# A change to a kernel

A Trainium2 kernel in Tile. Each change is traced through the code before it is run; then its result is given, and at the end why.

## The inputs

The reference program's inputs, by name, type and shape:

~~~text
x: float32 [8, 64, 64, 256]
L0_conv_w_qkv: float32 [256, 512]
L0_conv_b_qkv: float32 [512]
L0_conv_dw_kernel: float32 [3, 3, 256, 1]
L0_conv_dw_bias: float32 [256]
L0_conv_w_out: float32 [256, 256]
L0_conv_b_out: float32 [256]
L1_conv_wf: float32 [256, 32]
L1_conv_bf: float32 [32]
L1_conv_uf: float32 [1, 32]
L1_conv_wg: float32 [256, 32]
L1_conv_bg: float32 [32]
L1_conv_ug: float32 [1, 32]
L1_conv_wh: float32 [256, 32]
L1_conv_bh: float32 [32]
L1_conv_uh: float32 [1, 32]
L1_conv_wv: float32 [32, 256]
L1_conv_bv: float32 [256]
L1_conv_uv: float32 [1, 256]
L1_conv_gamma: float32 [1]
~~~

## The kernel

This version passes the check below. Parts that the changes do not touch are left out, as marked.

~~~python
from collections import defaultdict, deque
from contextlib import ExitStack
from functools import cache, partial
from types import SimpleNamespace
import concourse.bass as bass
import concourse.tile as tile
from concourse import mybir
from concourse._compat import with_exitstack
from concourse.masks import make_identity
F32 = mybir.dt.float32
I32 = mybir.dt.int32
AF = mybir.ActivationFunctionType
ALU = mybir.AluOpType
AX = mybir.AxisListType
P = 128
C = 256
H = W = 64
N = H * W
TB = 512
NB = N // TB
D = 32
NQ = P // D
L2_EPS = 1e-12
SUM_MAX, SUM_MIN = 1e20, 1e-20
def quad(r):
    return slice(r * D, (r + 1) * D)
HALVES = 2
QH = 5
AHEAD = 32
HV = (3, 6)
SCORES, VALUES, PROD, TURN, DRAIN = 0.96, 0.88, 0.86, 0.65, 0.11
EXP, EVICT, COPY, VIEW = 1.8, 0.62, 0.52, 0.42
ADD, NORM, SWISH, TAP, CONTEXT = 2.36, 2.5, 1.15, 0.77, 1.85
PE_LAG, LAG = 0.28, 0.1
SHUFFLE, LOAD, HALO = 8.0, 4.5, 2.6
class Task:
    def __init__(self, pieces, due=0, needs=(), after=(), ready=0, bank=False):
        self.pieces, self.due, self.ready = deque(pieces), due, ready
        self.needs, self.after, self.bank = list(needs), list(after), bank
        self.done, self.end, self.first = False, 0.0, None
    def begin(self):
        return max((n.end for n in self.needs), default=0.0)
    def work(self, engine):
        return sum(d for _, chain in self.pieces for e, d in chain if e == engine)
class Flow:
    def __init__(self):
        self.t = 0
        self.clock = dict(pe=0.0, act=0.0, dve=0.0)
        self.lanes = dict(pe=[], turn=[], act=[], dve=[], sp=[])
        self.open = None
        self.held = None
        self.exp_end = 0.0
    def add(self, lane, *args, **kw):
        task = Task(*args, **kw)
        task.lane = lane
        self.lanes[lane].append(task)
        return task
    def run(self, task):
        fn, chain = task.pieces.popleft()
        fn()
        now = task.begin()
        if task.lane == "sp":
            now = max(now, self.clock["pe"])
        for engine, took in chain:
            if engine in self.clock:
                now = max(now, self.clock[engine])
                self.clock[engine] = now + took
            now += took + (PE_LAG if engine == "pe" else LAG)
        task.end = now
        if task.bank:
            self.open = task if task.pieces else None
        if not task.pieces:
            task.done = True
            self.lanes[task.lane].remove(task)
    def require(self, *tasks):
        for task in tasks:
            while not task.done:
                self.require(*task.needs, *task.after)
                self.run(task)
    def waiting(self, lane):
        return [
            k
            for k in self.lanes[lane]
            if self.t >= k.ready
            and all(n.done for n in k.needs)
            and all(n.done for n in k.after)
            and (not k.bank or self.open in (None, k))
        ]
    def fill_pe(self, late):
        limit = self.exp_end + LAG - DRAIN
        begun = self.clock["pe"]
        while True:
            now = self.clock["pe"]
            tasks = [k for k in self.waiting("pe") if k.begin() <= now + 0.1]
            if not tasks:
                return
            if now == begun:
                total, rate = 0.0, 0.0
                soon = [k for k in self.lanes["pe"] + self.lanes["turn"] if k.due < self.t + AHEAD]
                for k in sorted(soon, key=lambda k: k.due):
                    total += k.work("pe")
                    rate = max(rate, total / max(1, k.due - self.t))
                goal = max(limit, begun + rate)
            for k in sorted(tasks, key=lambda k: (k is not self.open, k.due)):
                chain = dict(k.pieces[0][1])
                if k.due > self.t and "act" in chain:
                    evicted = max(self.clock["act"], now + chain["pe"] + PE_LAG) + chain["act"]
                    if evicted > late:
                        continue
                if now + chain["pe"] / 2 > goal and k.due > self.t:
                    continue
                self.run(k)
                break
            else:
                return
    def fill_act(self, late):
        while True:
            now = self.clock["act"]
            tasks = [
                k for k in self.waiting("act")
                if k.due <= self.t or max(now, k.begin()) + k.pieces[0][1][0][1] <= late
            ]
            if not tasks:
                return
            self.run(min(tasks, key=lambda k: k.due))
    def fill_dve(self):
        until = self.clock["pe"]
        while self.clock["dve"] < until:
            now = self.clock["dve"]
            tasks = self.waiting("dve")
            ready = [k for k in tasks if k.begin() <= now + 0.05]
            if ready:
                self.run(min(ready, key=lambda k: k.due))
                continue
            soon = min(tasks, key=lambda k: k.begin(), default=None)
            if soon is None or soon.begin() >= until:
                return
            self.run(soon)
    def step(self, scores, values):
        c = self.clock
        if scores:
            scores()
            c["pe"] = max(c["pe"] + DRAIN, self.exp_end + LAG) + SCORES
            c["act"] = max(c["act"], c["pe"] + PE_LAG) + EXP
            before, self.exp_end = self.exp_end, c["act"]
        else:
            before = self.exp_end
            c["pe"] = self.exp_end = max(c.values()) + 3.0
        for task in sorted(self.waiting("turn"), key=lambda k: k.due):
            if task.begin() <= c["pe"] + 0.1:
                self.run(task)
        if self.held:
            self.held()
            c["pe"] = max(c["pe"] + DRAIN, before + LAG) + VALUES
        self.held = values
        late = self.exp_end + LAG + DRAIN + SCORES + PE_LAG
        self.fill_act(late - 0.7)
        self.fill_pe(late)
        self.fill_act(late)
        self.fill_dve()
        for task in self.waiting("sp"):
            if task.due <= self.t:
                self.run(task)
        self.t += 1
    def drain(self):
        while any(self.lanes.values()) or self.held:
            self.step(None, None)
def part_of(n, terms):
    w = TB // HALVES
    return n % terms, slice(n // terms * w, (n // terms + 1) * w)
def product(nc, out, lhsT, rhs, start=True, stop=True):
    for r in range(lhsT.shape[1] // D):
        nc.tensor.matmul(out[quad(r), :], lhsT=lhsT[:, quad(r)], rhs=rhs, start=start, stop=stop)
@with_exitstack
def tile_attention_blocks(
    ctx: ExitStack,
    tc: tile.TileContext,
    xT: bass.AP,
    w_qkv: bass.AP,
    b_qkv: bass.AP,
    dw: bass.AP,
    dw_bias: bass.AP,
    w_out: bass.AP,
# ... lines 184 to 192 left out
):
    nc = tc.nc
    B = xT.shape[0]
    PSUM = bass.MemoryType.PSUM
    const = ctx.enter_context(tc.tile_pool(name="const", bufs=1))
    ps_mm = ctx.enter_context(tc.tile_pool(name="ps_mm", bufs=2, space=PSUM))
    def mm_tile(name):
        return ps_mm.tile([P, TB], F32, tag="mm", name=name)
    ident = const.tile([P, P], F32, name="ident")
    make_identity(nc, ident)
    ones = const.tile([P, P], F32, name="ones")
    nc.gpsimd.memset(ones, 1.0)
    wqkv_sb = const.tile([P, 2, 2 * C], F32, name="wqkv_sb")
    nc.sync.dma_start(out=wqkv_sb, in_=w_qkv.rearrange("(k p) m -> p k m", p=P))
    bqkv_sb = const.tile([P, 4], F32, name="bqkv_sb")
    nc.sync.dma_start(out=bqkv_sb, in_=b_qkv)
    dw_sb = const.tile([P, 2, 9], F32, name="dw_sb")
    nc.scalar.dma_start(out=dw_sb, in_=dw)
    nc.vector.tensor_scalar_mul(dw_sb, dw_sb, 1.0 / 6.0)
    dwb_sb = const.tile([P, 2], F32, name="dwb_sb")
    nc.scalar.dma_start(out=dwb_sb, in_=dw_bias)
    wout_sb = const.tile([P, 2, C], F32, name="wout_sb")
    nc.scalar.dma_start(out=wout_sb, in_=w_out.rearrange("(k p) m -> p k m", p=P))
    nc.vector.tensor_scalar_mul(wout_sb, wout_sb, 1.0 / 6.0)
    wcomb = const.tile([P, 2, 3 * D], F32, name="wcomb")
    bcomb = const.tile([P, 2], F32, name="bcomb")
    wv_sb = const.tile([P, NQ, C], F32, name="wv_sb")
    nc.gpsimd.memset(wv_sb, 0.0)
    bias_o = const.tile([P, 2], F32, name="bias_o")
    def second_layer_weights():
        prep_ctx = ExitStack()
        prep = prep_ctx.enter_context(tc.tile_pool(name="prep", bufs=2))
        def rows(ap, n, name):
            t = prep.tile([P, n], F32, name=name, bufs=1)
            nc.scalar.dma_start(out=t, in_=ap.to_broadcast([P, n]))
            return t
# ... lines 229 to 231 left out
        raw = prep.tile([P, 2, 3, D], F32, name="raw", bufs=1)
# ... lines 233 to 236 left out
        bout_c = prep.tile([P, 2], F32, name="bout_c", bufs=1)
        nc.scalar.dma_start(out=bout_c, in_=b_out)
        bv_c = prep.tile([P, 2], F32, name="bv_c", bufs=1)
        nc.scalar.dma_start(out=bv_c, in_=bv)
        b_raw = prep.tile([P, 2], F32, name="b_raw", bufs=1)
        nc.scalar.dma_start(out=b_raw, in_=bfgh)
        wv_raw = prep.tile([P, C], F32, name="wv_raw", bufs=1)
        for r in range(NQ):
            nc.scalar.dma_start(out=wv_raw[quad(r), :], in_=wv)
        def rsqrt_of(total, name):
            t = prep.tile([P, 1], F32, tag="sn_t", name=f"{name}_t")
            nc.vector.tensor_scalar_max(t, total, L2_EPS)
            nc.scalar.activation(t, t, AF.Sqrt)
            r = prep.tile([P, 1], F32, tag="sn_r", name=f"{name}_r")
            nc.vector.reciprocal(r, t)
            return r
        def inv_sigma(name, w3, u_r, kp):
            kc, n = len(w3), w3[0].shape[1]
            prod = prep.tile([P, C], F32, tag="sn_p", name=f"{name}_p")
# ... lines 256 to 258 left out
            a = prep.tile([P, 2], F32, tag="sn_a", name=f"{name}_a")
            nc.vector.tensor_reduce(a[:kp, :kc], pv, AX.X, ALU.add)
            a2 = prep.tile([P, 2], F32, tag="sn_a2", name=f"{name}_a2")
# ... lines 262 to 266 left out
            ss = prep.tile([P, 1], F32, tag="sn_s", name=f"{name}_s")
            nc.vector.tensor_reduce(ss, pa[:, :kc], AX.X, ALU.add)
            ra = rsqrt_of(ss, f"{name}_a")
            va = prep.tile([P, 2], F32, tag="sn_v", name=f"{name}_v")
            nc.vector.tensor_scalar_mul(va[:kp, :kc], a[:kp, :kc], ra[:kp])
            vb = prep.tile([P, 2, P], F32, tag="sn_vb", name=f"{name}_vb")
# ... lines 273 to 279 left out
            bs = prep.tile([P, C], F32, tag="sn_b", name=f"{name}_b")
# ... lines 281 to 286 left out
            sg = prep.tile([P, 1], F32, tag="sn_g", name=f"{name}_g")
            nc.vector.tensor_reduce(sg, prod[:, :n], AX.X, ALU.add)
            inv = prep.tile([P, 1], F32, tag="sn_i", name=f"{name}_i")
# ... lines 290 to 295 left out
        woutT = prep.tile([P, 2, C], F32, name="woutT", bufs=1)
# ... lines 297 to 315 left out
        for z, names in enumerate(((0, 1, 0, 1), (2, 2, 2, 2))):
            for r, name in enumerate(names):
                for k in range(2):
                    nc.tensor.matmul(
                        pb[quad(r), z : z + 1],
                        lhsT=fgh[:, k, quad(name)],
                        rhs=bout_c[:, k : k + 1],
                        start=(k == 0),
# ... lines 324 to 327 left out
        for r in range(NQ):
            nc.vector.tensor_scalar(
                wv_sb[quad(r), r, :], wv_raw[quad(r), :], inv[quad(r)], gam[quad(r)],
                ALU.mult, ALU.mult,
            )
# ... lines 333 to 335 left out
    seen = [const.tile([P, 2 * NB + 2, TB // D], F32, name=f"seen{i}") for i in range(2)]
    for t in seen:
        nc.gpsimd.memset(t, 1.0)
    def attention(images, load_x, out_rows, exact):
        pools = ExitStack()
        sfx = "e" if exact else ""
        out_bufs = 1 if exact else 2
        state = pools.enter_context(tc.tile_pool(name=f"state{sfx}", bufs=1))
        xpool = pools.enter_context(tc.tile_pool(name=f"xpool{sfx}", bufs=2))
        work = pools.enter_context(tc.tile_pool(name=f"work{sfx}", bufs=2))
        dram = pools.enter_context(
            tc.tile_pool(name=f"dram{sfx}", bufs=2, space=bass.MemoryType.DRAM)
        )
        ptp = pools.enter_context(tc.tile_pool(name=f"ptp{sfx}", bufs=3))
        ps_sc = pools.enter_context(tc.tile_pool(name=f"ps_sc{sfx}", bufs=1, space=PSUM))
        ps_av = pools.enter_context(tc.tile_pool(name=f"ps_av{sfx}", bufs=1, space=PSUM))
        qv = state.tile([P, NB, TB], F32, name="qv")
        kv = state.tile([P, NB, TB], F32, name="kv")
        act = [state.tile([P, 2, TB], F32, name=f"act{i}") for i in range(NB)]
        f4 = state.tile([P, N], F32, name="f4")
        gq = state.tile([P, 2, TB], F32, name="gq")
        h_sb = state.tile([P, N // P, D], F32, name="h_sb")
        all_scores = ps_sc.tile([P, NQ, TB], F32, name="s_all")
        def sc_tile(name):
            return all_scores
        def weights_of(sc, name, scale):
            pt = ptp.tile([P, NQ, TB], F32, tag="pt", name=name)
            nc.scalar.activation(pt, sc, AF.Exp, scale=scale)
            return pt
        def reciprocals(pz, rt, name):
            zt = work.tile([P, TB], F32, tag="zt", name=f"zt_{name}", bufs=1)
            nc.vector.transpose(zt, pz)
            z = zt.rearrange("p (b j) -> p b j", j=D)[:, :, 0]
            nc.vector.reciprocal(rt, z)
            rr = work.tile([P, TB], F32, tag="rr", name=f"rr_{name}", bufs=1)
            nc.vector.transpose(
                rr.rearrange("p (b j) -> p b j", j=D),
                rt.unsqueeze(2).to_broadcast([P, TB // D, D]),
            )
            return rr
        def negated_rows(negm, name):
            pm = mm_tile(f"pm_{name}")
            for r in range(NQ):
                for c in range(4):
                    nc.tensor.matmul(
                        pm[r * D : r * D + 1, c * P : (c + 1) * P],
                        lhsT=negm[:, c, r : r + 1],
                        rhs=ident,
                        start=True,
                        stop=True,
                    )
            nm = work.tile([P, TB], F32, tag="nm", name=f"nm_{name}", bufs=1)
            for r in range(NQ):
                row = slice(r * D, r * D + 1)
                nc.vector.tensor_copy(nm[row, :], pm[row, :])
            return nm
        def image(b):
            hv, qh, kh, kn, xt, vs, part = {}, {}, {}, {}, {}, {}, {}
            @cache
            def recs():
                return work.tile(
                    [P, 2 * NB + 2, TB // D], F32, tag="recs", name=f"recs_{b}", bufs=out_bufs
                )
            def note():
                for t, op in zip(seen, (ALU.max, ALU.min)):
                    nc.vector.tensor_tensor(t, t, recs(), op)
            def load(i):
                xt[i] = xpool.tile([P, 2, TB], F32, tag="x", name=f"x_{b}_{i}")
                nc.sync.dma_start(out=xt[i], in_=load_x(b, i))
            def project(i, m, n):
# ... lines 406 to 413 left out
                if n < 2 * HALVES - 1:
                    return
                bias = bqkv_sb[:, m : m + 1]
                if m == 0:
                    qh[i] = work.tile([P, TB], F32, tag="qh", name=f"qh_{b}_{i}", bufs=QH)
# ... lines 419 to 431 left out
                elif m == 2:
                    kh[i] = work.tile([P, TB], F32, tag="kh", name=f"kh_{b}_{i}", bufs=QH)
                    nc.scalar.activation(kh[i], pq, AF.Identity, bias=bias)
                else:
                    kn[i] = work.tile([P, TB], F32, tag="kn", name=f"kn_{b}_{i}", bufs=1)
# ... lines 437 to 443 left out
            def swish(i, half):
                k = (kn if half else kh)[i]
                t = work.tile([P, TB], F32, tag="relu", name=f"kt_{b}_{i}_{half}")
                nc.vector.tensor_scalar(t, k, 3.0, -3.0, ALU.min, ALU.max)
                v = state.tile(
# ... lines 449 to 463 left out
                if i:
                    before = hv[i - 1, half]
                    nc.gpsimd.tensor_copy(before[:, 9, 1 : W + 1], v[:, 1, 1 : W + 1])
                    nc.gpsimd.tensor_copy(v[:, 0, 1 : W + 1], before[:, 8, 1 : W + 1])
            def conv(i, half, taps):
                o = act[i][:, half, :].rearrange("p (r w) -> p r w", w=W)
                for tap in taps:
                    src = hv[i, half][:, tap // 3 : tap // 3 + 8, tap % 3 : tap % 3 + W]
                    wt = dw_sb[:, half, tap : tap + 1]
                    if tap == 0:
                        nc.scalar.activation(
                            o, src, AF.Identity, bias=dwb_sb[:, half : half + 1], scale=wt
                        )
                    else:
                        nc.vector.scalar_tensor_tensor(o, src, wt, o, ALU.mult, ALU.add)
            def sources(kind, i):
                return (qv[:, i, :], kv[:, i, :]) if kind else (qh[i], kh[i])
            def values(kind, i):
                k = sources(kind, i)[1]
                pt = mm_tile(f"pv_{b}_{kind}_{i}")
                for c in range(4):
                    cols = slice(c * P, (c + 1) * P)
                    product(nc, pt[:, cols], k[:, cols], ident)
                vs[kind, i] = work.tile([P, 4, P], F32, tag="vs", name=f"vs_{b}_{kind}_{i}")
                nc.scalar.copy(vs[kind, i], pt.rearrange("p (c d) -> p c d", c=4))
            def window_unit(kind, i):
                nm = f"{b}_{'hv'[kind]}{i}"
                u = {}
                def maxima():
                    q, k = sources(kind, i)
                    negm = work.tile([P, 4, NQ], F32, tag="negm", name=f"negm_{nm}")
                    for c in range(4):
                        sc = sc_tile(f"sm_{nm}_{c}")
                        for r in range(NQ):
                            nc.tensor.matmul(
                                sc[:, r, :], lhsT=q[quad(r), c * P : (c + 1) * P],
                                rhs=k[quad(r), :], start=True, stop=True,
                            )
                        nc.vector.tensor_reduce(negm[:, c, :], sc, AX.X, ALU.max, negate=True)
                    u["nm"] = negated_rows(negm, nm)
                def scores(c):
                    q, k = sources(kind, i)
                    if exact and c == 0:
                        maxima()
                    sc = sc_tile(f"s_{nm}_{c}")
                    for r in range(NQ):
                        nc.tensor.matmul(
                            sc[:, r, :], lhsT=k[quad(r), c * P : (c + 1) * P],
                            rhs=q[quad(r), :], start=True, stop=not exact,
                        )
                        if exact:
                            row = slice(r * D, r * D + 1)
                            nc.tensor.matmul(
                                sc[:, r, :], lhsT=ones[row, :], rhs=u["nm"][row, :],
                                start=False, stop=True,
                            )
                    u[c] = weights_of(sc, f"p_{nm}_{c}", D**-0.5)
                def weighted(c):
                    if c == 0:
                        u["num"] = ps_av.tile([P, TB], F32, tag="num", name=f"num_{nm}")
                    for r in range(NQ):
                        nc.tensor.matmul(
                            u["num"][quad(r), :], lhsT=vs[kind, i][:, c, quad(r)],
                            rhs=u[c][:, r, :], start=(c == 0), stop=(c == 3),
                        )
                def add():
                    u["acc"] = work.tile([P, NQ, TB], F32, tag="acc", name=f"acc_{nm}", bufs=1)
                    nc.vector.tensor_add(u["acc"], u.pop(0), u.pop(1))
                def sums(z):
                    if z == "acc":
                        u["sum"] = ps_av.tile([P, TB], F32, tag="sum", name=f"sum_{nm}")
                    pt = u.pop(z)
                    for r in range(NQ):
                        nc.tensor.matmul(
                            u["sum"][quad(r), :], lhsT=ones[:, :D], rhs=pt[:, r, :],
                            start=(z == "acc"), stop=(z == 3),
                        )
                def release():
                    u["num_sb"] = work.tile(
                        [P, TB], F32, tag="nums" if kind else "ctxh", name=f"nums_{nm}"
                    )
                    nc.scalar.copy(u["num_sb"], u["num"])
                def norm():
# ... lines 547 to 550 left out
                    if kind:
                        u["ctx"] = work.tile([P, NQ, P], F32, tag="shuf", name=f"shuf_{nm}")
                        via = dram.tile([P, NQ, P], F32, tag="via", name=f"via_{nm}")
                        nc.sync.dma_start(out=via, in_=num.rearrange("p (j c) -> p j c", j=4))
                        for j in range(4):
                            nc.sync.dma_start(
                                out=u["ctx"][quad(j), :, :],
                                in_=via.rearrange("(r d) j c -> d j r c", d=D)[:, j],
                            )
                def context():
                    a = act[i][:, kind, :]
                    if kind:
                        av = a.rearrange("p (s h m) -> p h s m", s=8, h=4)
                        ctx = u["ctx"].rearrange("p h (s m) -> p h s m", s=8)
                    else:
                        av, ctx = a, u["ctx"]
                    nc.vector.tensor_tensor(av, ctx, av, ALU.add)
                    r = work.tile([P, TB], F32, tag="relu", name=f"ct_{nm}")
                    nc.vector.tensor_scalar(r, a, 3.0, 0.0, ALU.add, ALU.max)
                    nc.vector.scalar_tensor_tensor(a, r, 6.0, a, ALU.min, ALU.mult)
                return SimpleNamespace(
                    steps=4, scores=scores, weighted=weighted, add=add, sums=sums,
                    release=release, norm=norm, context=context,
                )
            def fgh_tile(name):
                return work.tile([P, TB], F32, tag="fgh", name=f"{name}_{b}")
            def project_fg(p, n):
# ... lines 578 to 592 left out
                for i in (2 * p, 2 * p + 1):
                    z = i % 2 * 2
                    for r in range(NQ):
                        nc.sync.dma_start(out=f4[quad(r), i * TB : (i + 1) * TB], in_=t[quad(z)])
                    nc.sync.dma_start(out=gq[quad(i % NQ), i // NQ, :], in_=t[quad(z + 1)])
            def project_h(z, n):
                if n == 0:
# ... lines 600 to 602 left out
                for r in range(NQ):
                    nc.tensor.matmul(
                        pf[quad(r), cols],
                        lhsT=wcomb[:, k, quad(2)],
                        rhs=act[z * NQ + r][:, k, cols],
                        start=(k == 0), stop=(k == 1),
                    )
# ... lines 610 to 612 left out
            def turn_h(z):
                ph = mm_tile(f"ph_{b}_{z}")
                for c in range(4):
                    cols = slice(c * P, (c + 1) * P)
                    nc.tensor.transpose(ph[:, cols], part["ht", z][:, cols], ident)
                nc.vector.tensor_copy(
                    h_sb[:, z * 16 : (z + 1) * 16, :].rearrange("p (r c) d -> p c r d", c=4),
                    ph.rearrange("p (c r d) -> p c r d", c=4, d=D),
                )
            def global_unit(z):
                nm = f"{b}_l{z}"
                u = {}
                def maxima():
                    m = work.tile([P, 4, NQ, NB], F32, tag="max", name=f"max_{nm}", bufs=1)
                    for c in range(4):
                        for i in range(NB):
                            sc = sc_tile(f"sm_{nm}_{c}_{i}")
                            for r in range(NQ):
                                nc.tensor.matmul(
                                    sc[:, r, :],
                                    lhsT=gq[quad(r), z, c * P : (c + 1) * P],
                                    rhs=f4[quad(r), i * TB : (i + 1) * TB],
                                    start=True, stop=True,
                                )
                            nc.vector.tensor_reduce(m[:, c, :, i], sc, AX.X, ALU.max)
                    negm = work.tile([P, 4, NQ], F32, tag="negm", name=f"negm_{nm}")
                    nc.vector.tensor_reduce(negm, m, AX.X, ALU.max, negate=True)
                    u["nm"] = negated_rows(negm, nm)
                def scores(c):
                    if exact and c == 0:
                        maxima()
                    sc = sc_tile(f"s_{nm}_{c}")
                    for r in range(NQ):
                        nc.tensor.matmul(
                            sc[:, r, :], lhsT=f4[quad(r), c * P : (c + 1) * P],
                            rhs=gq[quad(r), z, :], start=True, stop=not exact,
                        )
                        if exact:
                            row = slice(r * D, r * D + 1)
                            nc.tensor.matmul(
                                sc[:, r, :], lhsT=ones[row, :], rhs=u["nm"][row, :],
                                start=False, stop=True,
                            )
                    u[c] = weights_of(sc, f"p_{nm}_{c}", 1.0)
                def weighted(c):
                    if c == 0:
                        u["num"] = ps_av.tile([P, TB], F32, tag="num", name=f"num_{nm}")
                    for r in range(NQ):
                        nc.tensor.matmul(
                            u["num"][quad(r), :], lhsT=h_sb[:, c, :], rhs=u[c][:, r, :],
                            start=(c == 0), stop=(c == 4 * NB - 1),
                        )
                def add(c):
                    if c == 1:
                        u["acc"] = work.tile([P, NQ, TB], F32, tag="acc", name=f"acc_{nm}", bufs=1)
                        nc.vector.tensor_add(u["acc"], u.pop(0), u.pop(1))
                    else:
                        nc.vector.tensor_add(u["acc"], u["acc"], u.pop(c))
                def release():
                    u["num_sb"] = work.tile([P, TB], F32, tag="nums", name=f"nums_{nm}")
                    nc.scalar.copy(u["num_sb"], u["num"])
                def sums():
                    u["sum"] = ps_av.tile([P, TB], F32, tag="sum", name=f"sum_{nm}")
                    for r in range(NQ):
                        nc.tensor.matmul(
                            u["sum"][quad(r), :], lhsT=ones[:, :D], rhs=u["acc"][:, r, :],
                            start=True, stop=True,
                        )
                def norm():
                    rr = reciprocals(u["sum"], recs()[:, 2 * NB + z, :], nm)
                    nc.vector.tensor_mul(u["num_sb"], u["num_sb"], rr)
                    if z and not exact:
                        note()
                def result(r, m, n):
# ... lines 687 to 689 left out
                    po = part["o", j, m]
                    rows = slice(m * P, (m + 1) * P)
                    k, cols = part_of(n, 3)
                    product(
                        nc,
                        po[:, cols],
                        wv_sb[:, r, rows] if k == 2 else wout_sb[:, k, rows],
                        u["num_sb"][:, cols] if k == 2 else act[j][:, k, cols],
                        k == 0,
                        k == 2,
                    )
                    if n == 3 * HALVES - 1:
                        ot = work.tile([P, TB], F32, tag="ot", name=f"ot_{nm}_{r}_{m}", bufs=out_bufs)
                        nc.scalar.activation(ot, po, AF.Identity, bias=bias_o[:, m : m + 1])
                        nc.sync.dma_start(out=out_rows(b, m)[:, j * TB : (j + 1) * TB], in_=ot)
                return SimpleNamespace(
                    steps=4 * NB, scores=scores, weighted=weighted, add=add,
                    release=release, sums=sums, norm=norm, result=result,
                )
            return SimpleNamespace(
                load=load, project=project, swish=swish, conv=conv, values=values,
                project_fg=project_fg, project_h=project_h, turn_h=turn_h,
# ... lines 712 to 714 left out
        flow = Flow()
        ims = [image(b) for b in images]
        units, t = [], 0
        def place(u, kind):
            nonlocal t
            u.t, u.kind = t, kind
            units.append(u)
            t += u.steps
# ... lines 723 to 738 left out
        def in_turn(tag, task):
            task.after += last_users[tag][-1:]
        def weights_ready(t):
            task = Task([])
            task.done, task.step = True, t
            weights[t] = task
            return task
        weights = {}
        for u in units:
# ... lines 748 to 768 left out
            else:
                acc = flow.add(
                    "dve", [(u.add, [("dve", ADD)])], u.t + 2, w[:2], ready=u.t + 2
                )
                in_turn("acc", acc)
                sums = []
                for z, need, due in (("acc", acc, 4), (2, w[2], 5), (3, w[3], 6)):
                    sums.append(
                        flow.add(
                            "pe", [(partial(u.sums, z), [("pe", PROD)])], u.t + due,
                            [need], sums[-1:], ready=u.t + due - 1,
                        )
                    )
# ... lines 782 to 785 left out
                total = sums[2]
            u.released = flow.add("act", [(u.release, [("act", COPY)])], e, ready=e)
            shuffle = [("dma", SHUFFLE)] if u.kind == "v" else []
            u.normed = flow.add(
                "dve", [(u.norm, [("dve", NORM), *shuffle])], e + 2, [total, u.released], ready=e
            )
            last_users["sum"].append(u.normed)
        queues = defaultdict(list)
        def two_behind(tag, first, *last):
            queue = queues[tag]
            if len(queue) > 1:
                first.after += queue[-2]
            queue.append(last)
        loads = []
        def load(im, i, *tasks):
            task = flow.add("sp", [(partial(im.load, i), [("dma", LOAD)])], 0)
            if len(loads) > 1:
                task.after += loads[-2]
            loads.append(tasks)
            for k in tasks:
                k.needs.append(task)
        def product_pieces(f, n, *end):
            pieces = [(partial(f, k), [("pe", PROD / HALVES)]) for k in range(n * HALVES)]
            pieces[-1] = (pieces[-1][0], [("pe", PROD / HALVES), *end])
            return pieces
        for n, im in enumerate(ims):
            last = ims[n - 1] if n else None
            h, v, l = im.h, im.v, im.l
            near, far, sw, cv, pv = {}, {}, {}, {}, {}
            im.near, im.far = near, far
            for i in range(NB):
                u = h[i]
                after = [near[i - 1, 0], near[i - 1, 2]] if i else []
                after += [sw[i - QH, 0], pv[0, i - QH]] if i >= QH else []
                ready = max(0, (last.l[0].t if last else u.t) - 4)
                for m in (0, 2):
                    near[i, m] = flow.add(
                        "pe", product_pieces(partial(im.project, i, m), 2, ("act", EVICT)),
                        u.t - 1, [], after, ready, True,
                    )
                pv[0, i] = flow.add(
                    "pe", [(partial(im.values, 0, i), [("pe", PROD), ("act", COPY)])], u.t,
                    [near[i, 2]], [], max(0, u.t - 3), True,
                )
                for m in (1, 3):
                    after = [sw[i - 1, 1]] if m == 3 and i else []
                    ready, due = (last.l[0].t, last.l[0].t + 5 * i + 9 + 12 * (i >= HV[1])) if last else (0, u.t + 1)
                    end = (("act", 2 * (VIEW if m == 1 else EVICT)),)
                    far[i, m] = flow.add(
                        "pe", product_pieces(partial(im.project, i, m), 2, *end), due,
                        [], after, ready, True,
                    )
                for half in range(2):
                    due = u.t + 2 if not half else (last.l[0].t + 5 * i + 10 + 12 * (i >= HV[1])) if last else u.t + 6
                    sw[i, half] = flow.add(
                        "dve", [(partial(im.swish, i, half), [("dve", SWISH), ("dma", HALO)])],
                        due, [far[i, 3] if half else near[i, 2]],
                        [sw[k, half] for k in (i - 1,) if i]
                        + ([cv[i - HV[half], half]] if i >= HV[half] else []),
                    )
                    for k in [i - 1] * (i > 0) + [i] * (i == NB - 1):
                        due = (h[k].t if not half else v[k].t) + 8
                        tap = flow.add(
                            "act", [(partial(im.conv, k, half, (0,)), [("act", EVICT)])],
                            due - 5, [sw[k, half], sw[i, half]],
                            last.results[k] if last else [],
                        )
                        taps = [
                            (partial(im.conv, k, half, (q,)), [("dve", TAP)]) for q in range(1, 9)
                        ]
                        cv[k, half] = flow.add("dve", taps, due, [tap])
            for i in range(NB):
                pv[1, i] = flow.add(
                    "pe", [(partial(im.values, 1, i), [("pe", PROD), ("act", COPY)])], v[i].t,
                    [far[k, 3] for k in range(NB)], [], v[i].t - 3, True,
                )
            context = {}
            for kind, us in enumerate((h, v)):
                for i, u in enumerate(us):
                    context[kind, i] = flow.add(
                        "dve", [(u.context, [("dve", CONTEXT)])], u.t + (12 if kind else 10),
                        [cv[i, kind], u.normed],
# ... lines 868 to 870 left out
            for kind, k in (("f", 0), ("f", 1), ("h", 0), ("f", 2), ("f", 3), ("h", 1)):
# ... lines 872 to 880 left out
                else:
                    due = l[0].t + 16 * k - 1
                    ph[k] = flow.add(
                        "pe", product_pieces(partial(im.project_h, k), 2, ("act", EVICT)),
                        due, [context[z, i] for z in range(2) for i in range(4 * k, 4 * k + 4)],
                        after, 0, True,
                    )
                    order.append(ph[k])
                    turned[k] = flow.add(
                        "turn", [(partial(im.turn_h, k), [("pe", TURN), ("dve", TAP)])], due + 1, [ph[k]]
                    )
            for z, u in enumerate(l):
                for r in range(NQ):
                    im.results[z * NQ + r] = [
                        flow.add(
                            "pe", product_pieces(partial(u.result, r, m), 3, ("act", EVICT)),
                            u.t + u.steps + (12 + 4 * r if z else 6 + 6 * r) + 2 * m, [u.normed], [], 0, True,
                        )
                        for m in range(2)
# ... lines 900 to 908 left out
            for z, u in enumerate(l):
                u.values = []
                u.used = [k for r in range(NQ) for k in im.results[z * NQ + r]]
            if exact:
                l[0].ahead = {0: [*order, *turned.values()]}
        for k, u in enumerate(units):
# ... lines 915 to 918 left out
        for n, im in enumerate(ims):
            for i in range(QH if n else 0, NB):
                more = [] if n else [im.far[i, 1], im.far[i, 3]]
                load(im, i, im.near[i, 0], im.near[i, 2], *more)
            if n + 1 < len(ims):
                nxt = ims[n + 1]
                load(nxt, 0, nxt.near[0, 0], nxt.near[0, 2])
                for i in range(NB):
                    load(nxt, i, nxt.far[i, 1], nxt.far[i, 3])
                    if i < QH - 1:
                        load(nxt, i + 1, nxt.near[i + 1, 0], nxt.near[i + 1, 2])
        def unit_scores(u, c):
            if u.kind:
                flow.require(*u.ahead.get(c, ()), *readers.pop(u.t + c - 3, ()))
            u.scores(c)
            if u.kind:
                weights[u.t + c].end = max(
                    flow.clock["act"], max(flow.clock["pe"], flow.exp_end) + SCORES + PE_LAG
                ) + EXP + LAG
        def unit_values(u, c, last):
            if c == 0 and u.kind:
                flow.require(*u.values, *([last.released] if last and last.kind else []))
            u.weighted(c)
        with tc.manual_schedule():
            last = None
            for u in units:
                for c in range(u.steps):
                    flow.step(partial(unit_scores, u, c), partial(unit_values, u, c, last))
                last = u
            flow.drain()
        pools.close()
    xv = xT.rearrange("b (k p) n -> b p k n", p=P)
    ov = out.rearrange("(b m p) n -> b m p n", m=2, p=P)
    attention(
        range(B),
        lambda b, i: xv[b, :, :, i * TB : (i + 1) * TB],
        lambda b, m: ov[b, m],
        exact=False,
    )
    check = ctx.enter_context(tc.tile_pool(name="check", bufs=1))
    lim = check.tile([P, 2], F32, name="lim")
    nc.vector.tensor_reduce(lim[:, 0:1], seen[0], AX.XY, ALU.max)
    nc.vector.tensor_reduce(lim[:, 1:2], seen[1], AX.XY, ALU.min)
    nc.vector.tensor_single_scalar(lim[:, 0:1], lim[:, 0:1], SUM_MAX, ALU.is_le)
    nc.vector.tensor_single_scalar(lim[:, 1:2], lim[:, 1:2], SUM_MIN, ALU.is_ge)
    good = mm_tile("good")
    nc.tensor.matmul(good[0:1, 0:2], lhsT=ones[:, 0:1], rhs=lim, start=True, stop=True)
    total = check.tile([1, 1], F32, name="total")
    nc.vector.tensor_reduce(total, good[0:1, 0:2], AX.X, ALU.add)
    flag = check.tile([1, 1], I32, name="flag")
    nc.vector.tensor_copy(flag, total)
    fine = nc.values_load(flag[0:1, 0:1], min_val=0, max_val=2 * P)
    with tc.If(fine < 2 * P):
        with tc.For_i(0, B) as b:
            attention(
# ... lines 974 to 977 left out
                lambda b, m: out[bass.ds(b * C + m * P, P), :],
                exact=True,
            )
def kernel(**inputs):
# ... lines 982 to 985 left out
    B = a["x"].shape[0]
    def columns(v, n):
        return v.reshape(n, P).T
    laid = {
        "xT": a["x"].reshape(B, N, C).transpose(0, 2, 1),
# ... lines 991 to 1008 left out
    for name, v in laid.items():
        v = np.ascontiguousarray(v)
        arrays[f"in_{name}"] = v
        args.append(
            nc.dram_tensor(f"in_{name}", v.shape, mybir.dt.from_np(v.dtype), kind="ExternalInput").ap()
        )
    args.append(nc.dram_tensor("out_0", (B * C, N), F32, kind="ExternalOutput").ap())
# ... lines 1016 to 1021 left out
~~~

## The check

Each version is built for the chip and then run in the instruction-level simulator with its race detector on. The run must end, and the outputs must be finite and agree with the reference within bounds. A version can fail by a data race, a semaphore race, a deadlock, NaN or inf, wrong values, a read of memory that it has not written, or a refusal by the build. The simulator fills memory that was never written with NaN and refuses most reads of bytes that still belong to an earlier tile. Tile gives a tile its slot at its first write; tiles of one tag take their slots in the order in which the code first writes them, while other ready work may be reordered; a deadlock over slots is found when the kernel is built.

## Change 1, to the kernel above

~~~diff
--- before.py
+++ after.py
@@ -29,7 +29,7 @@
 AHEAD = 32
 HV = (3, 6)
 SCORES, VALUES, PROD, TURN, DRAIN = 0.96, 0.88, 0.86, 0.65, 0.11
-EXP, EVICT, COPY, VIEW = 1.8, 0.62, 0.52, 0.42
+EXP, EVICT, COPY, VIEW = 1.88, 0.62, 0.52, 0.42
 ADD, NORM, SWISH, TAP, CONTEXT = 2.36, 2.5, 1.15, 0.77, 1.85
 PE_LAG, LAG = 0.28, 0.1
 SHUFFLE, LOAD, HALO = 8.0, 4.5, 2.6
@@ -87,7 +87,7 @@
             and (not k.bank or self.open in (None, k))
         ]
     def fill_pe(self, late):
-        limit = self.exp_end + LAG - DRAIN
+        limit = self.exp_end + LAG - DRAIN - SCORES / 2
         begun = self.clock["pe"]
         while True:
             now = self.clock["pe"]
@@ -140,8 +140,8 @@
         c = self.clock
         if scores:
             scores()
-            c["pe"] = max(c["pe"] + DRAIN, self.exp_end + LAG) + SCORES
-            c["act"] = max(c["act"], c["pe"] + PE_LAG) + EXP
+            c["pe"] = max(c["pe"] + DRAIN, self.exp_end + LAG - SCORES / 2) + SCORES
+            c["act"] = max(c["act"], c["pe"] - SCORES / 2 + PE_LAG) + EXP
             before, self.exp_end = self.exp_end, c["act"]
         else:
             before = self.exp_end
@@ -153,7 +153,7 @@
             self.held()
             c["pe"] = max(c["pe"] + DRAIN, before + LAG) + VALUES
         self.held = values
-        late = self.exp_end + LAG + DRAIN + SCORES + PE_LAG
+        late = self.exp_end + LAG + DRAIN + PE_LAG
         self.fill_act(late - 0.7)
         self.fill_pe(late)
         self.fill_act(late)
@@ -168,6 +168,8 @@
 def part_of(n, terms):
     w = TB // HALVES
     return n % terms, slice(n // terms * w, (n // terms + 1) * w)
+def halves():
+    return [slice(n * TB // 2, (n + 1) * TB // 2) for n in range(2)]
 def product(nc, out, lhsT, rhs, start=True, stop=True):
     for r in range(lhsT.shape[1] // D):
         nc.tensor.matmul(out[quad(r), :], lhsT=lhsT[:, quad(r)], rhs=rhs, start=start, stop=stop)
@@ -360,7 +362,8 @@
             return all_scores
         def weights_of(sc, name, scale):
             pt = ptp.tile([P, NQ, TB], F32, tag="pt", name=name)
-            nc.scalar.activation(pt, sc, AF.Exp, scale=scale)
+            for half in halves():
+                nc.scalar.activation(pt[:, :, half], sc[:, :, half], AF.Exp, scale=scale)
             return pt
         def reciprocals(pz, rt, name):
             zt = work.tile([P, TB], F32, tag="zt", name=f"zt_{name}", bufs=1)
@@ -506,17 +509,18 @@
                     if exact and c == 0:
                         maxima()
                     sc = sc_tile(f"s_{nm}_{c}")
-                    for r in range(NQ):
-                        nc.tensor.matmul(
-                            sc[:, r, :], lhsT=k[quad(r), c * P : (c + 1) * P],
-                            rhs=q[quad(r), :], start=True, stop=not exact,
-                        )
-                        if exact:
-                            row = slice(r * D, r * D + 1)
+                    for half in halves():
+                        for r in range(NQ):
                             nc.tensor.matmul(
-                                sc[:, r, :], lhsT=ones[row, :], rhs=u["nm"][row, :],
-                                start=False, stop=True,
+                                sc[:, r, half], lhsT=k[quad(r), c * P : (c + 1) * P],
+                                rhs=q[quad(r), half], start=True, stop=not exact,
                             )
+                            if exact:
+                                row = slice(r * D, r * D + 1)
+                                nc.tensor.matmul(
+                                    sc[:, r, half], lhsT=ones[row, :], rhs=u["nm"][row, half],
+                                    start=False, stop=True,
+                                )
                     u[c] = weights_of(sc, f"p_{nm}_{c}", D**-0.5)
                 def weighted(c):
                     if c == 0:
@@ -642,17 +646,18 @@
                     if exact and c == 0:
                         maxima()
                     sc = sc_tile(f"s_{nm}_{c}")
-                    for r in range(NQ):
-                        nc.tensor.matmul(
-                            sc[:, r, :], lhsT=f4[quad(r), c * P : (c + 1) * P],
-                            rhs=gq[quad(r), z, :], start=True, stop=not exact,
-                        )
-                        if exact:
-                            row = slice(r * D, r * D + 1)
+                    for half in halves():
+                        for r in range(NQ):
                             nc.tensor.matmul(
-                                sc[:, r, :], lhsT=ones[row, :], rhs=u["nm"][row, :],
-                                start=False, stop=True,
+                                sc[:, r, half], lhsT=f4[quad(r), c * P : (c + 1) * P],
+                                rhs=gq[quad(r), z, half], start=True, stop=not exact,
                             )
+                            if exact:
+                                row = slice(r * D, r * D + 1)
+                                nc.tensor.matmul(
+                                    sc[:, r, half], lhsT=ones[row, :], rhs=u["nm"][row, half],
+                                    start=False, stop=True,
+                                )
                     u[c] = weights_of(sc, f"p_{nm}_{c}", 1.0)
                 def weighted(c):
                     if c == 0:
@@ -933,7 +938,7 @@
             u.scores(c)
             if u.kind:
                 weights[u.t + c].end = max(
-                    flow.clock["act"], max(flow.clock["pe"], flow.exp_end) + SCORES + PE_LAG
+                    flow.clock["act"], max(flow.clock["pe"], flow.exp_end) + SCORES / 2 + PE_LAG
                 ) + EXP + LAG
         def unit_values(u, c, last):
             if c == 0 and u.kind:
~~~

### Trace

1. The diff, in order.
 - EXP goes from 1.8 to 1.88; only the model in `Flow` uses it.
 - `fill_pe` lowers `limit` by SCORES / 2.
 - `step` starts scores and exp half a SCORES earlier, and `late` loses SCORES.
 - `halves()` is new: slices 0:256 and 256:512.
 - `weights_of` issues two activations into one `pt` tile, tag "pt", 3 slots.
 - Window `scores` loops over half, then r, into `sc[:, r, half]`.
 - Global `scores` does the same with `f4` and `gq`.
 - `unit_scores` changes a model time only.

2. Shapes. `all_scores` is [128, 4, 512] fp32: 8 KiB a partition, four banks, bank r holding `sc[:, r, :]`. For half 0, r=0 the output is columns 0:256 of bank 0; a middle trip, half 0, r=3, is columns 0:256 of bank 3; the last, half 1, r=3, is columns 256:512 of bank 3. `rhs=q[quad(r), half]` is [32, 256] and lhsT is [32, 128]. Each output stays in one bank. The eight outputs cover all 2048 columns once.

3. Does the second half's `start=True` damage the first? The Trainium skill's PSUM page says that the flag clears written-bits over the whole bank in the touched quadrants and leaves the data. In the normal path each half is one matmul, so no later matmul adds to half 0 and the cleared bits do no harm.
 In the exact path, half 0, r=0 issues start, then the `ones[row, :]` matmul with `start=False` into the same columns. The bits set by the first make it add. Only then come the other banks, and half 1's start on bank 0 arrives after half 0's group has closed. `u["nm"][row, half]` is [1, 256], written in full by `negated_rows` before `scores` uses it.

4. Do two row tiles meet in one bank? Bank r takes `k[quad(r)]` and `ones[r * D : r * D + 1]`, both starting at partition 32r. Halves do not move a bank to another row tile, so every write to bank r comes from row tile r. That hazard is absent.

5. Does exp of half 0 collide with PE writing half 1 in the same banks? `nc.scalar.activation(pt[:, :, half], sc[:, :, half], ...)` reads banks 0 to 3 at columns 0:256, while half 1 writes columns 256:512 of those banks. The skill counts disjoint columns of one bank and quadrant as a collision. However, both accesses belong to the one tile `all_scores`, and Tile orders two engines on one bank of a tensor even when the bytes differ. In code order all eight matmuls precede both activations, so the first exp waits for all eight. The next step's first matmul waits for both exps. The hoped-for overlap is lost, and the accesses are ordered.

6. Is `pt` complete before use? The first activation gives it a slot and fills [:, :, 0:256]; the second fills 256:512. `weighted` reads `u[c][:, r, :]`, and `add` and `sums` read whole tiles. Each depends on both writes. Both activations come before `u[c]` is assigned. Reuse after three steps is forced by `readers.pop(u.t + c - 3, ())`, which is unchanged.

7. Operands. The activation reads a [128, 4, 256] PSUM view, row step 512, and writes fp32 SBUF. Partition comes from dim 0, and starts are multiples of 4 bytes. Each added activation follows another that writes disjoint bytes. No operand rule is broken.

8. The model changes issue order, so slots matter. With `late = exp_end + 0.1 + 0.11 + 0.28`, the margin past exp is 0.49; it was 1.45. After `scores()`, `clock["act"]` is at least `exp_end`. EVICT is 0.62 and COPY 0.52, so both exceed the margin. In `fill_pe` the test `evicted > late` therefore skips every evicting piece while `k.due > self.t`. A product's earlier pieces may run, but its last piece waits until due or until `require` runs it.

9. Can that hold the two "mm" slots? Take far[1,1], due h[1].t + 1 = 5. At t=3, near[1,0] and near[1,2] are forced; pv[0,1], due 4, is skipped for its copy; far[1,1] may then open. At t=4 pv[0,1] is barred by `self.open in (None, k)`. At t=5 `unit_values` requires it: far[1,1] holds one slot and pv takes the other, then is evicted. far[1,1] is due at 5 and finishes. Two slots suffice here.

10. Can three be wanted? After a required bank task ends, `self.open` becomes None although an older task is still partial. A second task may then open and wait for its due. A further `require`, or `turn_h`, would need a third slot while two partial owners come later in the queue. This could arise with a second image, whose near[0,0] and near[0,2] have no `after` between them. It needs one required task, a gap with no earlier-due product ready, then another required task. The f and h projections appear to be chained through `order`, but the f dues and the unit placement (lines 723 to 738 and 872 to 880) are left out. No concrete triple follows from the printed lines.

11. Do other tags lose protection when work comes later? "acc" is held by `in_turn`, "x" by `loads[-2]`, `num` by `last.released`, and act tiles by `last.results[k]`. These are done-conditions, not clock conditions. Overdue pieces pass both tests in `fill_pe`, and `require` walks needs and after. Data readiness does not rest on the altered constants.

12. Forecast. The riskiest new access is exp of one half beside matmuls into the other half of the same banks; Tile's per-bank ordering within `all_scores` closes it. Arithmetic and written-bits stay right. The remaining danger is a slot deadlock from partial products held until due, which is possible but not shown certain. A pass is somewhat more likely.

Verdict before the run: it passes the check (chance of passing: 62 in 100).

### Result

The version deadlocked.

~~~text
DeadlockException: Deadlock detected!
Tile pv_1_0_4_5479 (needed by I-5480, InstMatmult from kernel.py::175) is waiting for a slot of tag 'mm' of pool 'ps_mm' (bufs=2); all of that tag's slots are held by po_0_l1_0_0_5208, po_0_l1_0_1_5405.
If the tiles on a line above must be live at the same time, raise bufs= for their tag or give some of them another tag.
  line 1021, in kernel: with tile.TileContext(nc) as tc:
~~~

## Trying a fix

Step 10 found this: po_0_l1_0_0 stays partial, a required bank task resets `self.open` to None, po_0_l1_0_1 opens, and pv_1_0_4 wants a third slot of two. `run` must let only the owner clear or replace `open`; the shorter `late` merely exposed that.

~~~diff
--- before.py
+++ after.py
@@ -68,5 +68,5 @@
             now += took + (PE_LAG if engine == "pe" else LAG)
         task.end = now
-        if task.bank:
+        if task.bank and self.open in (None, task):
             self.open = task if task.pieces else None
         if not task.pieces:
~~~

A required bank task now leaves the open owner in place. `require` finishes each need before its parent's first piece, so at most one older partial product and one running product, `turn_h` or `negated_rows` tile want the two slots. The new risk is order: an owner waiting for its due bars other bank work until `require` forces it, and a left-out dependency could then show another slot cycle. That seems unlikely, since the printed reuse guards test `done`. Chance of passing: 85 in 100.

The patched version passed the check.

The run confirms that keeping the older owner in `open` removes the deadlock, and the patch cures the fault for the check; the patched version was not run on a chip. `late` and the half splits stay. That the shorter `late` "merely exposed" it was not run alone. "must" is too strong: `require` could instead finish the open product first. Other filler bank work now gives up its turn until the open product closes, even after a forced task ends. Step 10 found the mechanism only; the names of the `po` tiles come from the message.

## Why change 1 failed

The rule comes from the message and the code: tag "mm" has `bufs=2`, and a product keeps its slot until its last piece evicts it. At most one product may therefore stand partial when any other task asks for an "mm" tile.

Before the change the margin past exp was 1.45, so EVICT (0.62) or COPY (0.52) could fit early and a partial product could close before its due. With 0.49, neither fits while scores are being issued, until due or `require`.

On a chip. The build stops while the instructions are being ordered, so no program exists and nothing reaches a chip.

The trace in hindsight. Step 10 had the mechanism, then dropped it with "No concrete triple follows from the printed lines". It named `near[0,0]`, `near[0,2]` and the f and h projections, never the `result` tasks. Step 9 tested only `far[1,1]`, whose due is one step after its pv's, so the partial product closes soon.

The printed dues allow the triple, although the placement of the next image's windows is not printed. For `z` = 1 and `r` = 0 they are `u.t + u.steps + 12 + 2 * m`, with `ready` 0 and only `u.normed` needed; `u.normed` itself is due at `e + 2`. If `e` is the unit's end, as its use suggests, the first product can stand partial for about ten steps. Window units take 4 steps, each needing a pv at its start, so two forced products fit in that gap: the first clears `self.open`, the second `result` product opens, and the second forced product lacks a slot. Step 10's condition "a gap with no earlier-due product ready" is therefore wrong: the older product is ready and due first, but `fill_pe` passes over its evicting piece with `continue` and opens the next one. Step 1 missed that `unit_scores`, outside `Flow`, also adds EXP to a model time; this did not decide the result. Step 8's margins were right. Step 11's closing claim covers data readiness only, not "mm" slots.

To carry over. When a cost-model change postpones evictions, try every multi-piece product with a distant due against successive forced bank tasks, and count the slots held after each forced task resets the open-product marker.
